# A change to a kernel

A Trainium2 kernel in Tile for eight cores. Each change is traced through the code before it is run; then its result is given, and at the end why.

## The inputs

From the reference program:

~~~python
kernel_name = 'mk_prb_d1_jaxref_r8_5b882e'
~~~

The reference program's inputs, by name, type and shape, before any split over the cores:

~~~text
L0_attn_x: bfloat16 [16, 256, 128]
L0_attn_Wq: bfloat16 [128, 128]
L0_attn_bq: bfloat16 [128]
L0_attn_Wk: bfloat16 [128, 128]
L0_attn_bk: bfloat16 [128]
L0_attn_Wv: bfloat16 [128, 128]
L0_attn_bv: bfloat16 [128]
L0_attn_Wo: bfloat16 [128, 128]
L0_attn_bo: bfloat16 [128]
L0_attn_phase_modulators: bfloat16 [16, 16]
L0_attn_interference_weights: bfloat16 [16]
L0_ffn_gate_w: bfloat16 [8, 128]
L0_ffn_w1: bfloat16 [8, 128, 512]
L0_ffn_b1: bfloat16 [8, 512]
L0_ffn_w2: bfloat16 [8, 512, 128]
L0_ffn_b2: bfloat16 [8, 128]
~~~

## The kernel

This version passes the check below.

~~~python
import numpy as np
import concourse.bass as bass
import concourse.tile as tile
from concourse import mybir
from concourse.masks import make_identity
DT = mybir.dt
ALU = mybir.AluOpType
ACT = mybir.ActivationFunctionType
AX = mybir.AxisListType
BF, F32, I32 = DT.bfloat16, DT.float32, DT.int32
ALL = ("core_a", "core_b", "hbm")
NB, SEQ, EMB = 16, 256, 128
NT = NB * SEQ // 128
WL, HD, HPC = 16, 8, 2
NE, DFF, CAP = 8, 512, 640
NCH = 2
CB = NB // NCH
CT = CB * 2
SCALE = 1.0 / float(np.sqrt(HD))
def input_shard_spec():
    return {
        "L0_attn_Wq": (None, ALL),
        "L0_attn_Wk": (None, ALL),
        "L0_attn_Wv": (None, ALL),
        "L0_attn_bq": (ALL,),
        "L0_attn_bk": (ALL,),
        "L0_attn_phase_modulators": (None, ALL),
    }
def kernel(tc, ins, outs):
    nc = tc.nc
    ins = {k: v[tuple(slice(None) for _ in v.shape)] for k, v in ins.items()}
    V, S, G, PE = nc.vector, nc.scalar, nc.gpsimd, nc.tensor
    x = ins["L0_attn_x"]
    out = outs[0][:, :, :]
    groups = [list(range(8))]
    pid = G.partition_id()
    with (
        tc.sbuf_pool(name="const", bufs=1) as cp,
        tc.sbuf_pool(name="work", bufs=2) as wp,
        tc.sbuf_pool(name="epool", bufs=4) as ep,
        tc.psum_pool(name="ps_s", bufs=3) as ps_s,
        tc.psum_pool(name="ps_pv", bufs=2) as ps_pv,
        tc.psum_pool(name="ps_m", bufs=3) as ps_m,
    ):
        xs = cp.tile([128, NT, EMB], BF, name="xs")
        xv = x.rearrange("b (t p) e -> p (b t) e", p=128)
        for i, (a, b) in enumerate(((0, 4), (4, 10), (10, 16), (16, 24), (24, 32))):
            (nc.sync, nc.scalar)[i % 2].dma_start(out=xs[:, a:b, :], in_=xv[:, a:b, :])
        wqk = cp.tile([128, 128], BF, name="wqk")
        G.memset(wqk[:], 0.0)
        for j, nm in enumerate(("L0_attn_Wq", "L0_attn_Wk")):
            nc.sync.dma_start(
                out=wqk[:, 64 * j : 64 * j + 64].rearrange("p (h c) -> p h c", h=2)[:, :, 0:HD],
                in_=ins[nm].rearrange("e (h d) -> e h d", h=HPC),
            )
        wv = cp.tile([128, HPC * HD], BF, name="wv")
        nc.sync.dma_start(out=wv[:], in_=ins["L0_attn_Wv"][:, :])
        bqk = cp.tile([128, 1], BF, name="bqk")
        G.memset(bqk[:], 0.0)
        for j, nm in enumerate(("L0_attn_bq", "L0_attn_bk")):
            for h in range(HPC):
                nc.sync.dma_start(
                    out=bqk[64 * j + 32 * h : 64 * j + 32 * h + HD, :],
                    in_=ins[nm][h * HD : (h + 1) * HD].unsqueeze(1),
                )
        pm = cp.tile([128, WL, HPC], BF, name="pm")
        nc.scalar.dma_start(out=pm[:], in_=ins["L0_attn_phase_modulators"].unsqueeze(0).broadcast_to([128, WL, HPC]))
        iwb = cp.tile([128, WL], BF, name="iwb")
        nc.scalar.dma_start(out=iwb[:], in_=ins["L0_attn_interference_weights"].unsqueeze(0).broadcast_to([128, WL]))
        xo = cp.tile([128, 4, EMB], BF, name="xo")
        G.dma_start(out=xo[:], in_=x[bass.ds(pid * 2, 2), :, :].rearrange("b (t p) e -> p (b t) e", p=128))
        gw = cp.tile([NE, EMB], BF, name="gw")
        nc.sync.dma_start(out=gw[:], in_=ins["L0_ffn_gate_w"][:, :])
        b1r = cp.tile([32, 128], BF, name="b1r")
        nc.sync.dma_start(out=b1r[:], in_=ins["L0_ffn_b1"].rearrange("e (j f) -> (e j) f", f=128))
        b2r = cp.tile([1, NE, EMB], BF, name="b2r")
        nc.sync.dma_start(out=b2r[:], in_=ins["L0_ffn_b2"].unsqueeze(0))
        bvc = cp.tile([128, 1], BF, name="bvc")
        nc.sync.dma_start(out=bvc[:], in_=ins["L0_attn_bv"].unsqueeze(1))
        bor = cp.tile([1, EMB], BF, name="bor")
        nc.sync.dma_start(out=bor[:], in_=ins["L0_attn_bo"].unsqueeze(0))
        wo = cp.tile([128, EMB], BF, name="wo")
        nc.sync.dma_start(out=wo[:], in_=ins["L0_attn_Wo"][:, :])
        w1s = cp.tile([128, NE, DFF], BF, name="w1s")
        nc.sync.dma_start(out=w1s[:], in_=ins["L0_ffn_w1"].rearrange("e d f -> d e f"))
        w2s = cp.tile([128, NE, 4, EMB], BF, name="w2s")
        for e in range(NE):
            nc.sync.dma_start(out=w2s[:, e], in_=ins["L0_ffn_w2"][e].rearrange("(j p) d -> p j d", p=128))
        ident = cp.tile([128, 128], BF, name="ident")
        make_identity(nc, ident[:])
        identf = cp.tile([128, 128], F32, name="identf")
        make_identity(nc, identf[:])
        ones = cp.tile([128, 128], F32, name="ones")
        G.memset(ones[:], 1.0)
        onesb = cp.tile([128, 128], BF, name="onesb")
        G.memset(onesb[:], 1.0)
        tri = cp.tile([128, 128], BF, name="tri")
        G.memset(tri[:], 1.0)
        G.affine_select(out=tri[:], in_=tri[:], compare_op=ALU.is_ge, fill=0.0, base=0,
                        pattern=[[1, 128]], channel_multiplier=-1)
        lt = cp.tile([128, 8, 8], F32, name="lt")
        G.memset(lt[:], 1.0)
        G.affine_select(out=lt[:], in_=lt[:], compare_op=ALU.is_gt, fill=0.0, base=0,
                        pattern=[[1, 8], [-1, 8]], channel_multiplier=0)
        sel = cp.tile([128, 8], F32, name="sel")
        G.tensor_copy(out=sel[:].unsqueeze(1), in_=lt[:, bass.ds(pid, 1), :])
        epst = cp.tile([128, 1], F32, name="epst")
        G.memset(epst[:], 1e-5)
        ewt = cp.tile([128, NE], F32, name="ewt")
        G.iota(ewt[:], pattern=[[-1, NE]], base=NE, channel_multiplier=0, allow_small_or_imprecise_dtypes=True)
        nf = WL * HPC
        pmf = cp.tile([128, nf], F32, name="pmf")
        V.tensor_copy(out=pmf[:].rearrange("p (h w) -> p w h", h=HPC), in_=pm[:])
        ki = cp.tile([128, nf], I32, name="ki")
        V.tensor_scalar(out=ki[:], in0=pmf[:], scalar1=float(1 / np.pi), scalar2=None, op0=ALU.mult)
        kf = cp.tile([128, nf], F32, name="kf")
        V.tensor_copy(out=kf[:], in_=ki[:])
        PI_HI = 3.140625
        PI_LO = float(np.pi - 3.140625)
        V.scalar_tensor_tensor(out=pmf[:], in0=kf[:], scalar=-PI_HI, in1=pmf[:], op0=ALU.mult, op1=ALU.add)
        V.scalar_tensor_tensor(out=pmf[:], in0=kf[:], scalar=-PI_LO, in1=pmf[:], op0=ALU.mult, op1=ALU.add)
        sn = cp.tile([128, nf], F32, name="sn")
        S.activation(out=sn[:], in_=pmf[:], func=ACT.Sin)
        V.tensor_tensor(out=sn[:], in0=sn[:], in1=sn[:], op=ALU.mult)
        scl = cp.tile([128, nf], F32, name="scl")
        V.tensor_scalar(out=scl[:], in0=sn[:], scalar1=-SCALE, scalar2=SCALE, op0=ALU.mult, op1=ALU.add)
        iw16 = cp.tile([128, WL], F32, name="iw16")
        V.tensor_scalar(out=iw16[:], in0=iwb[:], scalar1=1.0 / WL, scalar2=None, op0=ALU.mult)
        siw = cp.tile([128, 1], F32, name="siw")
        V.tensor_reduce(out=siw[:], in_=iw16[:], axis=AX.X, op=ALU.add)
        def ln_stats(src, n, tag):
            st = wp.tile([128, n, 6], F32, name="st" + tag)
            for t in range(n):
                V.bn_stats(out=st[:, t, :], in_=src[:, t, :])
            sm = wp.tile([128, n], F32, name="sm" + tag)
            V.tensor_tensor(out=sm[:], in0=st[:, :, 1], in1=st[:, :, 4], op=ALU.add)
            df = wp.tile([128, n], F32, name="df" + tag)
            V.tensor_tensor(out=df[:], in0=st[:, :, 1], in1=st[:, :, 4], op=ALU.subtract)
            vs = wp.tile([128, n], F32, name="vs" + tag)
            V.tensor_tensor(out=vs[:], in0=st[:, :, 2], in1=st[:, :, 5], op=ALU.add)
            V.tensor_tensor(out=df[:], in0=df[:], in1=df[:], op=ALU.mult)
            V.scalar_tensor_tensor(out=vs[:], in0=df[:], scalar=32.0, in1=vs[:], op0=ALU.mult, op1=ALU.add)
            lg = wp.tile([128, n], F32, name="lg" + tag)
            S.activation(out=lg[:], in_=vs[:], func=ACT.Ln, scale=1.0 / 128, bias=epst[:])
            rs = wp.tile([128, n], F32, name="rs" + tag)
            S.activation(out=rs[:], in_=lg[:], func=ACT.Exp, scale=-0.5)
            nm = wp.tile([128, n], F32, name="nm" + tag)
            V.scalar_tensor_tensor(out=nm[:], in0=sm[:], scalar=-0.5, in1=rs[:], op0=ALU.mult, op1=ALU.mult)
            return sm, rs, nm
        xnT = cp.tile([128, NT * 128], BF, name="xnT")
        qT = cp.tile([64, NT * 128], BF, name="qT")
        kT = cp.tile([64, NT * 128], BF, name="kT")
        v9 = cp.tile([128, NT, HPC, HD + 1], BF, name="v9")
        G.memset(v9[:], 1.0)
        ssb = [[cp.tile([128, CB, 2, SEQ], F32, name=f"s{h}{c}") for c in range(NCH)] for h in range(HPC)]
        def prologue(t0, t1, first):
            n = t1 - t0
            sm, rs, nm = ln_stats(xs[:, t0:t1, :], n, f"_{n}")
            for g in range(t0, t1, 4):
                xn = wp.tile([128, 4, EMB], BF, name="xn")
                for t in range(4):
                    i = g - t0 + t
                    V.tensor_scalar(out=xn[:, t, :], in0=xs[:, g + t, :], scalar1=rs[:, i : i + 1],
                                    scalar2=nm[:, i : i + 1], op0=ALU.mult, op1=ALU.add)
                pt = ps_m.tile([128, 512], BF, name="mm")
                for t in range(4):
                    PE.transpose(pt[:, 128 * t : 128 * t + 128], xn[:, t, :], ident[:])
                cols = slice(g * 128, g * 128 + 512)
                (S.copy if first else V.tensor_copy)(out=xnT[:, cols], in_=pt[:])
                pq = ps_m.tile([128, 512], F32, name="mm")
                PE.matmul(pq[:], lhsT=wqk[:], rhs=xnT[:, cols], start=True, stop=True)
                V.tensor_scalar(out=qT[:, cols], in0=pq[0:64, :], scalar1=bqk[0:64, :], scalar2=None, op0=ALU.add)
                V.tensor_scalar(out=kT[:, cols], in0=pq[64:128, :], scalar1=bqk[64:128, :], scalar2=None, op0=ALU.add)
                pvv = ps_m.tile([128, 4, HPC, HD], F32, name="mm")
                for t in range(4):
                    PE.matmul(pvv[:, t], lhsT=xnT[:, (g + t) * 128 : (g + t + 1) * 128], rhs=wv[:], start=True, stop=True)
                V.tensor_copy(out=v9[:, g : g + 4, :, 0:HD], in_=pvv[:])
                for b in (g // 2, g // 2 + 1):
                    for h in range(HPC):
                        ps = ps_s.tile([128, 2, SEQ], F32, name="ps")
                        for kt in range(2):
                            PE.matmul(ps[:, kt], lhsT=kT[32 * h : 32 * h + HD, (2 * b + kt) * 128 : (2 * b + kt + 1) * 128],
                                      rhs=qT[32 * h : 32 * h + HD, b * SEQ : (b + 1) * SEQ], start=True, stop=True)
                        V.tensor_copy(out=ssb[h][b // CB][:, b % CB], in_=ps[:])
        base = cp.tile([128, 4, EMB], BF, name="base")
        base_all = cp.tile([128, 8, 4, EMB], BF, name="base_all")
        def moe():
            sm, rs, nm = ln_stats(xo[:], 4, "_o")
            xno = wp.tile([128, 4, EMB], BF, name="xno")
            for t in range(4):
                V.tensor_scalar(out=xno[:, t, :], in0=xo[:, t, :], scalar1=rs[:, t : t + 1],
                                scalar2=nm[:, t : t + 1], op0=ALU.mult, op1=ALU.add)
            yield
            pg = ps_m.tile([128, 512], BF, name="mm")
            PE.transpose(pg[:, 0:NE], gw[:], ident[0:NE, 0:NE])
            PE.transpose(pg[:, 128:160], b1r[:], ident[0:32, 0:32])
            gT = cp.tile([128, NE], BF, name="gT")
            V.tensor_copy(out=gT[:], in_=pg[:, 0:NE])
            b1s = cp.tile([128, 32], F32, name="b1s")
            V.tensor_copy(out=b1s[:], in_=pg[:, 128:160])
            yield
            pt = ps_m.tile([128, 512], BF, name="mm")
            for t in range(4):
                PE.transpose(pt[:, 128 * t : 128 * t + 128], xo[:, t, :], ident[:])
            xoT = cp.tile([128, 512], BF, name="xoT")
            V.tensor_copy(out=xoT[:], in_=pt[:])
            pt2 = ps_m.tile([128, 512], BF, name="mm")
            for t in range(4):
                PE.transpose(pt2[:, 128 * t : 128 * t + 128], xno[:, t, :], ident[:])
            xnoT = cp.tile([128, 512], BF, name="xnoT")
            V.tensor_copy(out=xnoT[:], in_=pt2[:])
            yield
            pl = ps_m.tile([128, 5, NE], F32, name="mm")
            for t in range(4):
                PE.matmul(pl[:, t], lhsT=xoT[:, 128 * t : 128 * t + 128], rhs=gT[:], start=True, stop=True)
            PE.matmul(pl[:, 4], lhsT=onesb[:], rhs=gT[:], start=True, stop=True)
            gs = cp.tile([128, NE], F32, name="gs")
            V.tensor_scalar(out=gs[:], in0=pl[:, 4], scalar1=-0.5, scalar2=None, op0=ALU.mult)
            lgt = cp.tile([128, 4, NE], F32, name="lgt")
            for t in range(4):
                V.scalar_tensor_tensor(out=lgt[:, t], in0=gs[:], scalar=sm[:, t : t + 1], in1=pl[:, t], op0=ALU.mult, op1=ALU.add)
            V.tensor_tensor(out=lgt[:], in0=lgt[:], in1=rs[:].unsqueeze(2).broadcast_to([128, 4, NE]), op=ALU.mult)
            mx = cp.tile([128, 4], F32, name="mx")
            V.tensor_reduce(out=mx[:], in_=lgt[:], axis=AX.X, op=ALU.max)
            mxb = mx[:].unsqueeze(2).broadcast_to([128, 4, NE])
            V.tensor_tensor(out=lgt[:], in0=lgt[:], in1=mxb, op=ALU.subtract)
            yield
            mk = cp.tile([128, 4, NE], F32, name="mk")
            V.scalar_tensor_tensor(out=mk[:], in0=lgt[:], scalar=0.0, in1=ewt[:].unsqueeze(1).broadcast_to([128, 4, NE]),
                                   op0=ALU.is_equal, op1=ALU.mult)
            fm = cp.tile([128, 4], F32, name="fm")
            V.tensor_reduce(out=fm[:], in_=mk[:], axis=AX.X, op=ALU.max)
            mkb = cp.tile([128, 4, NE], BF, name="mkb")
            V.tensor_tensor(out=mkb[:], in0=mk[:], in1=fm[:].unsqueeze(2).broadcast_to([128, 4, NE]), op=ALU.is_equal)
            ex = cp.tile([128, 4, NE], F32, name="ex")
            S.activation(out=ex[:], in_=lgt[:], func=ACT.Exp)
            zz = cp.tile([128, 4], F32, name="zz")
            V.tensor_reduce(out=zz[:], in_=ex[:], axis=AX.X, op=ALU.add)
            pr = cp.tile([128, 4], F32, name="pr")
            V.reciprocal(out=pr[:], in_=zz[:])
            yield
            pc = ps_m.tile([128, 4, NE], F32, name="mm")
            pcs = ps_m.tile([128, NE], F32, name="mm")
            for t in range(4):
                PE.matmul(pcs[:], lhsT=onesb[:], rhs=mkb[:, t], start=(t == 0), stop=(t == 3))
            cnt = cp.tile([128, NE], F32, name="cnt")
            V.tensor_copy(out=cnt[:], in_=pcs[:])
            cnt_all = cp.tile([128, 8, NE], F32, name="cnt_all")
            with tc.collective(replica_groups=groups, shared_outs=[cnt_all[:]], sems=1) as cc:
                inc = cc.remote_dma_broadcast_einops(cnt_all[:], cnt[:], remote_sem=cc.sems[0], repeat="R p f -> S p R f")
                cc.wait_inc(cc.sems[0], inc, acquire=[cnt_all[:]])
            for t in range(4):
                for t2 in range(t + 1):
                    PE.matmul(pc[:, t], lhsT=(tri if t2 == t else onesb)[:], rhs=mkb[:, t2], start=(t2 == 0), stop=(t2 == t))
            rk = cp.tile([128, 4, NE], F32, name="rk")
            V.tensor_copy(out=rk[:], in_=pc[:])
            yield
            off = cp.tile([128, 8, NE], F32, name="off")
            V.tensor_tensor(out=off[:], in0=cnt_all[:], in1=sel[:].unsqueeze(2).broadcast_to([128, 8, NE]), op=ALU.mult)
            offs = cp.tile([128, NE], F32, name="offs")
            V.tensor_reduce(out=offs[:], in_=off[:].rearrange("p r e -> p e r"), axis=AX.X, op=ALU.add)
            V.tensor_tensor(out=rk[:], in0=rk[:], in1=offs[:].unsqueeze(1).broadcast_to([128, 4, NE]), op=ALU.add)
            gate = cp.tile([128, 4, NE], F32, name="gate")
            V.scalar_tensor_tensor(out=gate[:], in0=rk[:], scalar=CAP + 0.5, in1=mkb[:], op0=ALU.is_lt, op1=ALU.mult)
            V.tensor_tensor(out=gate[:], in0=gate[:], in1=pr[:].unsqueeze(2).broadcast_to([128, 4, NE]), op=ALU.mult)
            yield
            bvr = cp.tile([128, 128], BF, name="bvr")
            V.tensor_scalar(out=bvr[:], in0=onesb[:], scalar1=bvc[:], scalar2=None, op0=ALU.mult)
            pb = ps_m.tile([128, 2, EMB], F32, name="mm")
            PE.matmul(pb[:, 0], lhsT=bvr[:], rhs=wo[:], start=True, stop=True)
            PE.matmul(pb[:, 1], lhsT=onesb[0:1, :], rhs=bor[:], start=True, stop=True)
            crow = cp.tile([128, EMB], F32, name="crow")
            V.tensor_scalar(out=crow[:], in0=pb[:, 0], scalar1=siw[:], scalar2=None, op0=ALU.mult)
            V.tensor_tensor(out=crow[:], in0=crow[:], in1=pb[:, 1], op=ALU.add)
            acc = cp.tile([128, 4, EMB], F32, name="macc")
            V.tensor_tensor(out=acc[:], in0=xo[:], in1=crow[:].unsqueeze(1).broadcast_to([128, 4, EMB]), op=ALU.add)
            yield
            for e in range(NE):
                hts = []
                for j in range(4):
                    ph = ps_m.tile([128, 512], F32, name="mm")
                    PE.matmul(ph[:], lhsT=w1s[:, e, 128 * j : 128 * j + 128], rhs=xnoT[:], start=True, stop=True)
                    ht = wp.tile([128, 512], BF, name=f"ht{j}")
                    V.tensor_scalar(out=ht[:], in0=ph[:], scalar1=b1s[:, 4 * e + j : 4 * e + j + 1], scalar2=0.0,
                                    op0=ALU.add, op1=ALU.max)
                    hts.append(ht)
                    if j == 1:
                        yield
                yield
                py = ps_m.tile([128, 4, EMB], F32, name="mm")
                PE.matmul(py[:], lhsT=onesb[0:1, :], rhs=b2r[:, e, :].unsqueeze(1).broadcast_to([1, 4, EMB]), start=True, stop=False)
                for t in range(4):
                    for j in range(4):
                        PE.matmul(py[:, t], lhsT=hts[j][:, 128 * t : 128 * t + 128], rhs=w2s[:, e, j], start=False,
                                  stop=(t == 3 and j == 3))
                for t in range(4):
                    dst = base if e == NE - 1 else acc
                    V.scalar_tensor_tensor(out=dst[:, t], in0=py[:, t], scalar=gate[:, t, e : e + 1], in1=acc[:, t],
                                           op0=ALU.mult, op1=ALU.add)
                yield
            with tc.collective(replica_groups=groups, shared_outs=[base_all[:]], sems=1) as cc:
                inc = cc.remote_dma_broadcast_einops(base_all[:], base[:], remote_sem=cc.sems[0], repeat="R p t f -> S p R t f")
                cc.wait_inc(cc.sems[0], inc, acquire=[base_all[:]])
            yield
        comb = cp.tile([128, NCH, CT, HPC, HD], BF, name="comb")
        combT = cp.tile([16, NT * 128], BF, name="combT")
        combA = cp.tile([128, NT * 128], BF, name="combA")
        mit = moe()
        def pump():
            next(mit, None)
        prologue(0, 4, True)
        prologue(4, CT, False)
        done2 = [CT]
        for c in range(NCH):
            for h in range(HPC):
                acc = wp.tile([128, CT, HD], F32, name="acc")
                for w in range(WL):
                    E = ep.tile([128, CB, 2, SEQ], BF, name="E")
                    sc = scl[:, h * WL + w : h * WL + w + 1]
                    pieces = ((0, 2), (2, CB)) if (c == 0 and h == 0 and w < 2) else ((0, CB),)
                    for a, b in pieces:
                        S.activation(out=E[:, a:b], in_=ssb[h][c][:, a:b], func=ACT.Exp, scale=sc)
                    pv = ps_pv.tile([128, CT, HD + 1], F32, name="pv")
                    for b in range(CB):
                        for qt in range(2):
                            for kt in range(2):
                                PE.matmul(pv[:, 2 * b + qt], lhsT=E[:, b, kt, 128 * qt : 128 * qt + 128],
                                          rhs=v9[:, 2 * (c * CB + b) + kt, h, :], start=(kt == 0), stop=(kt == 1))
                    r = wp.tile([128, CT], F32, name="r")
                    V.reciprocal(out=r[:], in_=pv[:, :, HD])
                    p = acc if w == 0 else wp.tile([128, CT, HD], F32, name="p")
                    V.scalar_tensor_tensor(out=p[:], in0=pv[:, :, 0:HD], scalar=iw16[:, w : w + 1],
                                           in1=r[:].unsqueeze(2).broadcast_to([128, CT, HD]), op0=ALU.mult, op1=ALU.mult)
                    if w == WL - 1:
                        G.tensor_tensor(out=comb[:, c, :, h, :], in0=acc[:], in1=p[:], op=ALU.add)
                    elif w:
                        G.tensor_tensor(out=acc[:], in0=acc[:], in1=p[:], op=ALU.add)
                    if c == 0 and h == 0 and w < 4:
                        prologue(CT + 4 * w, CT + 4 * w + 4, False)
                    else:
                        pump()
            for g in range(0, CT, 4):
                pt = ps_m.tile([16, 512], BF, name="mm")
                for t in range(4):
                    PE.transpose(pt[:, 128 * t : 128 * t + 128], comb[:, c, g + t].rearrange("p h d -> p (h d)"), ident[:])
                V.tensor_copy(out=combT[:, (c * CT + g) * 128 : (c * CT + g + 4) * 128], in_=pt[:])
        for _ in mit:
            pass
        with tc.collective(replica_groups=groups, shared_outs=[combA[:]], sems=1) as cc:
            inc = cc.remote_dma_broadcast_einops(combA[:], combT[:], remote_sem=cc.sems[0], repeat="R p f -> S (R p) f")
            cc.wait_inc(cc.sems[0], inc, acquire=[combA[:]])
        ov = out.rearrange("b (t p) e -> p (b t) e", p=128)
        bav = base_all[:].rearrange("p r t e -> p (r t) e")
        for g in range(0, NT, 4):
            po = ps_m.tile([128, 4, EMB], F32, name="mm")
            for t in range(4):
                PE.matmul(po[:, t], lhsT=combA[:, (g + t) * 128 : (g + t + 1) * 128], rhs=wo[:], start=True, stop=True)
            ot = wp.tile([128, 4, EMB], BF, name="ot")
            V.tensor_tensor(out=ot[:], in0=po[:], in1=bav[:, g : g + 4, :], op=ALU.add)
            (nc.sync, nc.scalar)[(g // 4) % 2].dma_start(out=ov[:, g : g + 4, :], in_=ot[:])
~~~

## The check

Each version is built for the chip and then run in the instruction-level simulator with its race detector on. The run must end, and the outputs must be finite and agree with the reference within bounds. A version can fail by a data race, a semaphore race, a deadlock, NaN or inf, wrong values, a read of memory that it has not written, or a refusal by the build. The simulator fills memory that was never written with NaN and refuses most reads of bytes that still belong to an earlier tile. Tile gives a tile its slot at its first write; tiles of one tag take their slots in the order in which the code first writes them, while other ready work may be reordered; a deadlock over slots is found when the kernel is built.

## Change 1, to the kernel above

~~~diff
--- before.py
+++ after.py
@@ -13,9 +13,10 @@
 NT = NB * SEQ // 128
 WL, HD, HPC = 16, 8, 2
 NE, DFF, CAP = 8, 512, 640
-NCH = 2
-CB = NB // NCH
+CB = 8
 CT = CB * 2
+PIECES = ((0, 0, 2), (0, 2, 8), (1, 0, 8), (0, 8, 16), (1, 8, 14), (1, 14, 16))
+SENDS = {3: (0, 8), 4: (8, 14), 5: (14, 16)}
 SCALE = 1.0 / float(np.sqrt(HD))
 def input_shard_spec():
     return {
@@ -104,8 +105,6 @@
                         pattern=[[1, 8], [-1, 8]], channel_multiplier=0)
         sel = cp.tile([128, 8], F32, name="sel")
         G.tensor_copy(out=sel[:].unsqueeze(1), in_=lt[:, bass.ds(pid, 1), :])
-        epst = cp.tile([128, 1], F32, name="epst")
-        G.memset(epst[:], 1e-5)
         ewt = cp.tile([128, NE], F32, name="ewt")
         G.iota(ewt[:], pattern=[[-1, NE]], base=NE, channel_multiplier=0, allow_small_or_imprecise_dtypes=True)
         nf = WL * HPC
@@ -140,10 +139,18 @@
             V.tensor_tensor(out=vs[:], in0=st[:, :, 2], in1=st[:, :, 5], op=ALU.add)
             V.tensor_tensor(out=df[:], in0=df[:], in1=df[:], op=ALU.mult)
             V.scalar_tensor_tensor(out=vs[:], in0=df[:], scalar=32.0, in1=vs[:], op0=ALU.mult, op1=ALU.add)
-            lg = wp.tile([128, n], F32, name="lg" + tag)
-            S.activation(out=lg[:], in_=vs[:], func=ACT.Ln, scale=1.0 / 128, bias=epst[:])
+            V.tensor_scalar(out=vs[:], in0=vs[:], scalar1=1.0 / 128, scalar2=1e-5, op0=ALU.mult, op1=ALU.add)
+            yi = wp.tile([128, n], I32, name="yi" + tag)
+            V.tensor_scalar(out=yi[:], in0=vs[:].bitcast(I32), scalar1=1, scalar2=None, op0=ALU.arith_shift_right)
+            V.tensor_scalar(out=yi[:], in0=yi[:], scalar1=-1.0, scalar2=float(0x5F3759DF), op0=ALU.mult, op1=ALU.add)
             rs = wp.tile([128, n], F32, name="rs" + tag)
-            S.activation(out=rs[:], in_=lg[:], func=ACT.Exp, scale=-0.5)
+            y = yi[:].bitcast(F32)
+            for it in range(3):
+                t = wp.tile([128, n], F32, name="nt" + tag)
+                V.scalar_tensor_tensor(out=t[:], in0=y, scalar=-0.5, in1=y, op0=ALU.mult, op1=ALU.mult)
+                V.tensor_tensor(out=t[:], in0=t[:], in1=vs[:], op=ALU.mult)
+                V.scalar_tensor_tensor(out=rs[:], in0=t[:], scalar=1.5, in1=y, op0=ALU.add, op1=ALU.mult)
+                y = rs[:]
             nm = wp.tile([128, n], F32, name="nm" + tag)
             V.scalar_tensor_tensor(out=nm[:], in0=sm[:], scalar=-0.5, in1=rs[:], op0=ALU.mult, op1=ALU.mult)
             return sm, rs, nm
@@ -152,7 +159,7 @@
         kT = cp.tile([64, NT * 128], BF, name="kT")
         v9 = cp.tile([128, NT, HPC, HD + 1], BF, name="v9")
         G.memset(v9[:], 1.0)
-        ssb = [[cp.tile([128, CB, 2, SEQ], F32, name=f"s{h}{c}") for c in range(NCH)] for h in range(HPC)]
+        ssb = [cp.tile([128, NB, 2, SEQ], F32, name=f"s{h}") for h in range(HPC)]
         def prologue(t0, t1, first):
             n = t1 - t0
             sm, rs, nm = ln_stats(xs[:, t0:t1, :], n, f"_{n}")
@@ -181,7 +188,7 @@
                         for kt in range(2):
                             PE.matmul(ps[:, kt], lhsT=kT[32 * h : 32 * h + HD, (2 * b + kt) * 128 : (2 * b + kt + 1) * 128],
                                       rhs=qT[32 * h : 32 * h + HD, b * SEQ : (b + 1) * SEQ], start=True, stop=True)
-                        V.tensor_copy(out=ssb[h][b // CB][:, b % CB], in_=ps[:])
+                        V.tensor_copy(out=ssb[h][:, b], in_=ps[:])
         base = cp.tile([128, 4, EMB], BF, name="base")
         base_all = cp.tile([128, 8, 4, EMB], BF, name="base_all")
         def moe():
@@ -302,59 +309,61 @@
                 inc = cc.remote_dma_broadcast_einops(base_all[:], base[:], remote_sem=cc.sems[0], repeat="R p t f -> S p R t f")
                 cc.wait_inc(cc.sems[0], inc, acquire=[base_all[:]])
             yield
-        comb = cp.tile([128, NCH, CT, HPC, HD], BF, name="comb")
-        combT = cp.tile([16, NT * 128], BF, name="combT")
-        combA = cp.tile([128, NT * 128], BF, name="combA")
+        comb = cp.tile([128, NT, HPC, HD], BF, name="comb")
         mit = moe()
-        def pump():
-            next(mit, None)
-        prologue(0, 4, True)
-        prologue(4, CT, False)
-        done2 = [CT]
-        for c in range(NCH):
-            for h in range(HPC):
-                acc = wp.tile([128, CT, HD], F32, name="acc")
-                for w in range(WL):
-                    E = ep.tile([128, CB, 2, SEQ], BF, name="E")
-                    sc = scl[:, h * WL + w : h * WL + w + 1]
-                    pieces = ((0, 2), (2, CB)) if (c == 0 and h == 0 and w < 2) else ((0, CB),)
-                    for a, b in pieces:
-                        S.activation(out=E[:, a:b], in_=ssb[h][c][:, a:b], func=ACT.Exp, scale=sc)
-                    pv = ps_pv.tile([128, CT, HD + 1], F32, name="pv")
-                    for b in range(CB):
-                        for qt in range(2):
-                            for kt in range(2):
-                                PE.matmul(pv[:, 2 * b + qt], lhsT=E[:, b, kt, 128 * qt : 128 * qt + 128],
-                                          rhs=v9[:, 2 * (c * CB + b) + kt, h, :], start=(kt == 0), stop=(kt == 1))
-                    r = wp.tile([128, CT], F32, name="r")
-                    V.reciprocal(out=r[:], in_=pv[:, :, HD])
-                    p = acc if w == 0 else wp.tile([128, CT, HD], F32, name="p")
-                    V.scalar_tensor_tensor(out=p[:], in0=pv[:, :, 0:HD], scalar=iw16[:, w : w + 1],
-                                           in1=r[:].unsqueeze(2).broadcast_to([128, CT, HD]), op0=ALU.mult, op1=ALU.mult)
-                    if w == WL - 1:
-                        G.tensor_tensor(out=comb[:, c, :, h, :], in0=acc[:], in1=p[:], op=ALU.add)
-                    elif w:
-                        G.tensor_tensor(out=acc[:], in0=acc[:], in1=p[:], op=ALU.add)
-                    if c == 0 and h == 0 and w < 4:
-                        prologue(CT + 4 * w, CT + 4 * w + 4, False)
-                    else:
-                        pump()
-            for g in range(0, CT, 4):
-                pt = ps_m.tile([16, 512], BF, name="mm")
-                for t in range(4):
-                    PE.transpose(pt[:, 128 * t : 128 * t + 128], comb[:, c, g + t].rearrange("p h d -> p (h d)"), ident[:])
-                V.tensor_copy(out=combT[:, (c * CT + g) * 128 : (c * CT + g + 4) * 128], in_=pt[:])
-        for _ in mit:
-            pass
-        with tc.collective(replica_groups=groups, shared_outs=[combA[:]], sems=1) as cc:
-            inc = cc.remote_dma_broadcast_einops(combA[:], combT[:], remote_sem=cc.sems[0], repeat="R p f -> S (R p) f")
-            cc.wait_inc(cc.sems[0], inc, acquire=[combA[:]])
         ov = out.rearrange("b (t p) e -> p (b t) e", p=128)
         bav = base_all[:].rearrange("p r t e -> p (r t) e")
-        for g in range(0, NT, 4):
-            po = ps_m.tile([128, 4, EMB], F32, name="mm")
-            for t in range(4):
-                PE.matmul(po[:, t], lhsT=combA[:, (g + t) * 128 : (g + t + 1) * 128], rhs=wo[:], start=True, stop=True)
-            ot = wp.tile([128, 4, EMB], BF, name="ot")
-            V.tensor_tensor(out=ot[:], in0=po[:], in1=bav[:, g : g + 4, :], op=ALU.add)
-            (nc.sync, nc.scalar)[(g // 4) % 2].dma_start(out=ov[:, g : g + 4, :], in_=ot[:])
+        def finish(b0, b1):
+            n = 2 * (b1 - b0)
+            cT = cp.tile([16, n * 128], BF, name=f"cT{b0}")
+            cA = cp.tile([128, n * 128], BF, name=f"cA{b0}")
+            for g in range(0, n, 4):
+                pt = ps_m.tile([16, 512], BF, name="mm")
+                for t in range(4):
+                    PE.transpose(pt[:, 128 * t : 128 * t + 128], comb[:, 2 * b0 + g + t].rearrange("p h d -> p (h d)"), ident[:])
+                V.tensor_copy(out=cT[:, g * 128 : (g + 4) * 128], in_=pt[:])
+            with tc.collective(replica_groups=groups, shared_outs=[cA[:]], sems=1) as cc:
+                inc = cc.remote_dma_broadcast_einops(cA[:], cT[:], remote_sem=cc.sems[0], repeat="R p f -> S (R p) f")
+                cc.wait_inc(cc.sems[0], inc, acquire=[cA[:]])
+            for g in range(0, n, 4):
+                po = ps_m.tile([128, 4, EMB], F32, name="mm")
+                for t in range(4):
+                    PE.matmul(po[:, t], lhsT=cA[:, (g + t) * 128 : (g + t + 1) * 128], rhs=wo[:], start=True, stop=True)
+                ot = wp.tile([128, 4, EMB], BF, name="ot")
+                V.tensor_tensor(out=ot[:], in0=po[:], in1=bav[:, 2 * b0 + g : 2 * b0 + g + 4, :], op=ALU.add)
+                nc.sync.dma_start(out=ov[:, 2 * b0 + g : 2 * b0 + g + 4, :], in_=ot[:])
+        prologue(0, 4, True)
+        for i, (h, b0, b1) in enumerate(PIECES):
+            nb = b1 - b0
+            acc = wp.tile([128, CT, HD], F32, name="acc")[:, 0 : 2 * nb]
+            for w in range(WL):
+                E = ep.tile([128, CB, 2, SEQ], BF, name="E")
+                S.activation(out=E[:, 0:nb], in_=ssb[h][:, b0:b1], func=ACT.Exp, scale=scl[:, h * WL + w : h * WL + w + 1])
+                pv = ps_pv.tile([128, CT, HD + 1], F32, name="pv")[:, 0 : 2 * nb]
+                for b in range(nb):
+                    for qt in range(2):
+                        for kt in range(2):
+                            PE.matmul(pv[:, 2 * b + qt], lhsT=E[:, b, kt, 128 * qt : 128 * qt + 128],
+                                      rhs=v9[:, 2 * (b0 + b) + kt, h, :], start=(kt == 0), stop=(kt == 1))
+                r = wp.tile([128, CT], F32, name="r")[:, 0 : 2 * nb]
+                V.reciprocal(out=r, in_=pv[:, :, HD])
+                p = acc if w == 0 else wp.tile([128, CT, HD], F32, name="p")[:, 0 : 2 * nb]
+                V.scalar_tensor_tensor(out=p, in0=pv[:, :, 0:HD], scalar=iw16[:, w : w + 1],
+                                       in1=r.unsqueeze(2).broadcast_to([128, 2 * nb, HD]), op0=ALU.mult, op1=ALU.mult)
+                if w == WL - 1:
+                    G.tensor_tensor(out=comb[:, 2 * b0 : 2 * b1, h, :], in0=acc, in1=p, op=ALU.add)
+                elif w:
+                    G.tensor_tensor(out=acc, in0=acc, in1=p, op=ALU.add)
+                if i == 0 and w in (0, 2, 4):
+                    t0 = 4 + 2 * w
+                    prologue(t0, t0 + 4, False)
+                elif i == 2 and w in (0, 2, 4, 6):
+                    t0 = 16 + 2 * w
+                    prologue(t0, t0 + 4, False)
+                elif i:
+                    next(mit, None)
+            if i in SENDS:
+                if i == 5:
+                    for _ in mit:
+                        pass
+                finish(*SENDS[i])
~~~

### Trace

1. Hunks in order.
   - Constants: `NCH` goes; `CB = 8`, so `CT` stays 16. `PIECES` and `SENDS` are new.
   - `epst` and its memset go.
   - `ln_stats`: Ln and Exp become an integer seed plus three Newton trips on VectorE. Tags `yi`, `nt` are new; `lg` goes.
   - `ssb`: four F32 tiles become two of [128, 16, 2, 256], and the score copy is indexed by `b`.
   - `comb` loses its chunk axis; `combT`, `combA` become `cT{b0}`, `cA{b0}`.
   - The tail becomes `finish`, called three times: transposes, collective, projection, output DMA on `nc.sync`.
   - The main loop runs over six pieces, with prologues and `next(mit, None)` moved.

2. Names. Is anything removed still read? `epst` was used only by the Ln activation, also removed. `NCH`, `done2`, `pump`, `combT` and `combA` have no remaining reader. `bav` is formed before `base_all` is written, but it is only a view; its read is dated in step 7.

3. Rsqrt seed. `vs` becomes vs/128 + 1e-5, the same argument that Ln took through `scale` and `bias`. `vs[:].bitcast(I32)` is shifted right by 1 into I32. The Trainium skill's page on DVE scalar operands says shifts work on raw bits with a raw immediate, so the integer `1` is the right kind of operand. The arithmetic stands in a separate instruction, so no bitwise and arithmetic op share one.
   For vs = 1.0 the bits are 0x3F800000, shifted 0x1FC00000 = 532676608. Next comes -1.0 * 532676608 + 1597463007 = 1064786399, about 0x3F7759DF, or 0.966 as a float. The same page says this ALU is fp32 and inexact past 2^24. Is that harmful? Rounding at this size moves the bits by some tens, a few parts in a million of the seed, far below the seed's own 3 % error. The result is positive and below 2^31, so the I32 store does not overflow.

4. Newton trips. `t` = -0.5·y·y, then times vs, then `rs` = (t + 1.5)·y. With y = 0.966: t = -0.4666, rs = 0.998; next about 0.999995; then 1.0 to fp32. Trips two and three read and write `rs` in place through `y = rs[:]`, with equal patterns, so each element is read before its own write; the half-offset hazard of two-port modes needs a shifted overlap, and there is none. `nt` has two slots for three tiles, each dead after its trip's last line. vs is at least 1e-5, so no NaN arises. All operands sit in SBUF from partition 0.

5. Scores. First trip: `prologue(0, 4, True)` with g = 0 writes batches 0 and 1 for both heads. Piece 0 is (0, 0, 2): Exp reads `ssb[0][:, 0:2]`, and v9 indices 0 to 3 are written. Prologues at w = 0, 2, 4 take t0 = 4, 8, 12, hence batches 2 to 7. Piece 1 (0, 2, 8) reads exactly those. Piece 2 (1, 0, 8) reads head 1, batches 0 to 7, while t0 = 16, 20, 24, 28 fill batches 8 to 15. Piece 3 (0, 8, 16) follows them; its last v9 index is 2·15 + 1 = 31. Every score has a writer earlier in the code.

6. Sliced tiles. For nb = 2, `E[:, 0:2]` is written and b runs 0, 1, so no unwritten E is read. `pv` is cut to 4 columns, every one written by a kt = 0, kt = 1 pair; `r`, `p` and `acc` are cut alike. For nb = 6 the cut is 12 and for nb = 8 it is 16. `start` clears bits over the bank, yet each pair ends before the next begins, so the sums survive. At w = 0 `p` is `acc`; at w = 15 the sum goes to `comb[:, 2*b0:2*b1, h, :]`, shape [128, 2nb, 8], matching.

7. The generator. Is `base_all` written before `finish(0, 8)` reads it? Yields in `moe`: 8 up to `acc`, then 3 for each of 8 experts, 24 more, making 32; the 33rd `next` traces the base collective. Piece 1 gives 16 calls, piece 2 gives 12 (w other than 0, 2, 4, 6), and piece 3 gives 16. Call 33 is piece 3, w = 4; `finish(0, 8)` comes after w = 15, at 44 calls. The line `if i in SENDS` therefore stands after the write, and Tile sees read after write. Exhausted calls return None.

8. `comb` per send. `finish(0, 8)` needs head 0 from pieces 0 and 1 and head 1 from piece 2. `finish(8, 14)` needs pieces 3 and 4. `finish(14, 16)` needs pieces 3 and 5. All are done by then. Widths n = 16, 12, 4 are multiples of 4; the last slice is `bav[:, 28:32]`, in bounds. Heads of eight cores give 8·16 = 128 rows of `cA`, in the order that `wo` had before. The output columns 0:16, 16:28 and 28:32 cover all 32.

9. Collectives. Three `cA` tiles have distinct names in a pool with bufs = 1, so no send lands on another's buffer, and each block takes its own `sems=1`. The inside of `tc.collective` is not printed. Can cores block each other? Each core's send depends on its transposes and copies, which precede its wait; all cores run one program in one order. No core's send waits for the `po` that reads its `cA`, so no circle forms.

10. Slots. PSUM stays 3 + 2 + 3 banks. At each yield, are `mm` tiles left unread? `pg`, `pt`, `pl`, `ph` and `py` are consumed before their yields, and `pc` is copied to `rk` before its own. Prologues between pumps in piece 2 hence find no held slot. `ht0` to `ht3` are shared with nobody else. In `finish`, each `pt` is copied before the next need, and `po` is drained by V into `ot`. SBUF: `ssb` is 64 KiB before and after; `cT` totals 4096 + 3072 + 1024 = 8192 bytes, as `combT`; the 12-wide statistics tags vanish. No slot cycle or growth shows.

11. Weighing. No fault was found. The riskiest new access is the `bav` read in `finish(0, 8)`, closed by the 33rd `next` at piece 3, w = 4. What stays uncertain is the builder's treatment of the integer shift and the unprinted inside of five collectives. The forecast is that the run ends with values agreeing with the reference.

Verdict before the run: it passes the check (chance of passing: 84 in 100).

### Result

The version passed the check.

## Why change 1 passed

A near version read memory that it had not written, or went out of bounds:

~~~text
concourse.bass_interp.WorkerFailure: Worker process crashed during simulation: 1 (exit code 1), 2 (exit code 1), 3 (exit code 1), 4 (exit code 1), 5 (exit code 1), 6 (exit code 1), 7 (exit code 1), 8 (exit code 1)
Worker 1 raised RuntimeError: Attempt to read data for sbuf tensor base_all_210 (id: 43) accessed memory that's uninitialized
(The other workers' errors are in this exception's `raised`, and on stderr.)
~~~

From that version to this one:

~~~diff
--- before.py
+++ after.py
@@ -17,5 +17,5 @@
 CT = CB * 2
 PIECES = ((0, 0, 2), (0, 2, 8), (1, 0, 8), (0, 8, 16), (1, 8, 14), (1, 14, 16))
-SENDS = {2: (0, 8), 4: (8, 14), 5: (14, 16)}
+SENDS = {3: (0, 8), 4: (8, 14), 5: (14, 16)}
 SCALE = 1.0 / float(np.sqrt(HD))
 def input_shard_spec():
~~~

The riskiest place is the read of `bav`, a view of `base_all`, in the first `finish`. `base_all` is written only by the collective at the end of `moe()`, and that code is traced only when the generator is pumped far enough.

The generator yields 8 times up to `acc`, then 3 times for each of 8 experts. That makes 32, so the 33rd `next(mit, None)` traces the collective. Piece 0 pumps nothing, piece 1 gives 16 calls and piece 2 gives 12, because four of its trips run `prologue`. That is 28 by the end of piece 2. Piece 3 reaches call 33 at `w = 4` and ends at 44.

`SENDS = {3: (0, 8), 4: (8, 14), 5: (14, 16)}` puts the first `finish` after piece 3, so the write is traced before the read and `acquire=[base_all[:]]` makes that later read wait for the arrivals.

The near version had `2: (0, 8)`. After 28 calls the generator stood inside expert 6, and the add in `finish` was traced with no earlier writer to depend on. Its message names `base_all_210` as "uninitialized". The deciding rule on `wait_inc`: a read of a buffer named in `acquire=` waits for the count only if it is traced after the declaration.

On a chip. No chip run of this version is shown, and a pass in the simulator leaves that open.

The trace in hindsight. Step 7 decided it: 8 + 24 yields, the collective at call 33 in piece 3 at `w = 4`, and `finish(0, 8)` after 44 calls. Its recount agrees with the code, and the near version's message confirms that this was the place to look.

Step 9 rested on the unprinted inside of `tc.collective`. The pass settles, for the simulator, the doubts of step 11: the build accepted the integer shift, and the five collectives ended without a deadlock or a reported race. The seed and three Newton trips of steps 3 and 4 also stayed within the check's bounds.

To carry over. When a consumer is moved earlier in a kernel whose producer is traced by a pumped generator, count the yields and the `next` calls made before the consumer, leaving out the trips that run something else. The producer's write must be traced before the read.
